# A change to a kernel

A Trainium2 kernel in Tile for eight cores. Each change is traced through the code before it is run; then its result is given, and at the end why.

## The inputs

From the reference program:

~~~python
kernel_name = 'mk_sandwich_d1_jaxref_r8_17b569'
_drawn_inputs = setup_float32
def setup_float32(seed: int=0):
    np.random.seed(seed)
    _w = jnp.asarray
    def _L0_attn_setup():
        import jax, jax.numpy as jnp
        import numpy as np
        K_FACTOR = 0.5
        key = jax.random.key(0)
        k1, k2, k3, k4 = jax.random.split(key, 4)
        B, S, H, I = (1, 256, 512, 1376)
        x = jax.random.normal(k1, (B, S, H), dtype=jnp.float32)
        w_gate = jax.random.normal(k2, (I, H), dtype=jnp.float32) * 0.02
        w_up = jax.random.normal(k3, (I, H), dtype=jnp.float32) * 0.02
        w_down = jax.random.normal(k4, (H, I), dtype=jnp.float32) * 0.02
        return {'x': x, 'w_gate': w_gate, 'w_up': w_up, 'w_down': w_down}
    _L0_attn_in = _L0_attn_setup()
    def _L0_ffn_setup():
        import jax, jax.numpy as jnp
        import numpy as np
        BLOCK = 128
        def weight_dequant(w, scale, block=BLOCK):
            O, I = w.shape
            wb = w.reshape(O // block, block, I // block, block)
            return (wb * scale[:, None, :, None]).reshape(O, I)
        key = jax.random.key(0)
        k1, k2, k3 = jax.random.split(key, 3)
        B, S, D_IN, D_OUT = (4, 256, 512, 512)
        x = jax.random.normal(k1, (B, S, D_IN), dtype=jnp.float32)
        weight = jax.random.normal(k2, (D_OUT, D_IN), dtype=jnp.float32)
        weight_scale = jax.random.uniform(k3, (D_OUT // BLOCK, D_IN // BLOCK), dtype=jnp.float32, minval=0.5, maxval=1.5)
        return {'x': x, 'weight': weight, 'weight_scale': weight_scale}
    _L0_ffn_in = _L0_ffn_setup()
    _d = {'L0_attn_x': _L0_attn_in['x'], 'L0_attn_w_gate': _L0_attn_in['w_gate'], 'L0_attn_w_up': _L0_attn_in['w_up'], 'L0_attn_w_down': _L0_attn_in['w_down'], 'L0_ffn_weight': _L0_ffn_in['weight'], 'L0_ffn_weight_scale': _L0_ffn_in['weight_scale']}
    _x0 = _d['L0_attn_x']
    _d['L0_attn_x'] = jax.random.normal(jax.random.fold_in(jax.random.key(0), 1), (1, 2048, 512), dtype=_x0.dtype)
    del _x0
    return _d
def setup_float32(seed=0):
    import zlib
    import numpy as np
    out = dict(_drawn_inputs(seed))
    spreads = {}
    factors = {}
    for name, (base, spread) in spreads.items():
        noise = np.random.default_rng([zlib.crc32(name.encode()), seed]).standard_normal(out[name].shape)
        drawn = base * np.exp(spread * noise) if base else spread * noise
        out[name] = jnp.asarray(drawn.astype(out[name].dtype))
    for name, factor in factors.items():
        out[name] = (out[name] * factor).astype(out[name].dtype)
    return out
def setup_inputs():
    return {k: jnp.asarray(v).astype(jnp.bfloat16) for k, v in setup_float32(0).items()}
~~~

## The kernel

This version passes the check below.

~~~python
from concourse import mybir
import concourse.bass as bass
from concourse.libnrt import PhysicalAddress, logical_to_physical_core_id, get_dma_mask_from_physical
from concourse.masks import make_identity
F32 = mybir.dt.float32
BF16 = mybir.dt.bfloat16
ACT = mybir.ActivationFunctionType
OP = mybir.AluOpType
H = 512
I = 1376
KEEP = 688
EPS = 1e-5
NIT = 12
CH = [(0, 512), (512, 512), (1024, 352)]
def input_shard_spec():
    return {"L0_attn_x": (None, ("core_a", "core_b", "hbm"), None)}
def kernel(tc, ins, outs):
    nc = tc.nc
    x = ins["L0_attn_x"]
    wg, wu, wd = ins["L0_attn_w_gate"], ins["L0_attn_w_up"], ins["L0_attn_w_down"]
    wf, wsc = ins["L0_ffn_weight"], ins["L0_ffn_weight_scale"]
    out = outs[0]
    with (
        tc.sbuf_pool(name="c", bufs=1) as cp,
        tc.sbuf_pool(name="t2", bufs=2) as tp,
        tc.sbuf_pool(name="st", bufs=4) as sp,
        tc.psum_pool(name="pm", bufs=6) as pm,
        tc.psum_pool(name="pt", bufs=2) as pt,
    ):
        ident = cp.tile([128, 128], BF16, name="ident")
        make_identity(nc, ident[:])
        eps = cp.tile([128, 1], F32, name="eps")
        nc.vector.memset(eps[:], EPS)
        xs = []
        for t in range(2):
            xt = cp.tile([128, H], BF16, name=f"x{t}")
            nc.sync.dma_start(out=xt[:], in_=x[0, t * 128:(t + 1) * 128, :])
            xs.append(xt)
        wgT = cp.tile([128, 4, I], BF16, name="wgT")
        for c0, cn in CH:
            nc.sync.dma_start_transpose(out=wgT[:, :, c0:c0 + cn], in_=wg[c0:c0 + cn, :])
        wuT = cp.tile([128, 4, I], BF16, name="wuT")
        for c0, cn in CH:
            nc.sync.dma_start_transpose(out=wuT[:, :, c0:c0 + cn], in_=wu[c0:c0 + cn, :])
        wdT = cp.tile([128, 11, H], BF16, name="wdT")
        nc.sync.dma_start_transpose(out=wdT[:, 0:10, :], in_=wd[:, 0:1280])
        nc.sync.dma_start_transpose(out=wdT[:, 10:11, :], in_=wd[:, 1248:1376])
        wfT = cp.tile([128, 4, H], BF16, name="wfT")
        nc.sync.dma_start_transpose(out=wfT[:, :, :], in_=wf[:, :])
        sc = cp.tile([128, 4, 4], BF16, name="sc")
        nc.gpsimd.dma_start(out=sc[:], in_=wsc[:, :].unsqueeze(0).to_broadcast([128, 4, 4]))
        wfS = cp.tile([128, 4, 4, 128], BF16, name="wfS")
        for o in range(4):
            for i in range(4):
                nc.gpsimd.tensor_scalar(
                    out=wfS[:, i, o, :], in0=wfT[:, i, o * 128:(o + 1) * 128],
                    scalar1=sc[:, o, i:i + 1], scalar2=1.0, op0=OP.mult, op1=OP.mult)
        def rstd_of(src, tag):
            st = sp.tile([128, 6], F32, name="bst")
            nc.vector.bn_stats(out=st[:], in_=src)
            mv = sp.tile([128, 2], F32, name="mv")
            nc.vector.bn_aggr(out=mv[:], in_=st[:])
            sd = sp.tile([128, 1], F32, name="sd")
            nc.scalar.activation(out=sd[:], in_=mv[:, 1:2], func=ACT.Sqrt, bias=eps[:], scale=1.0)
            rs = sp.tile([128, 1], F32, name="rs")
            nc.vector.reciprocal(out=rs[:], in_=sd[:])
            return mv, rs
        def transpose4(src, dst_fn):
            p = pt.tile([128, 4, 128], BF16, name="ptr")
            for k in range(4):
                nc.tensor.transpose(p[:, k, :], src[:, k * 128:(k + 1) * 128], ident[:])
            nc.vector.tensor_copy(dst_fn, p[:])
        xnT = cp.tile([128, 4, 256], BF16, name="xnT")
        for t in range(2):
            mv, rs = rstd_of(xs[t][:], "x")
            xn = tp.tile([128, H], BF16, name="xn")
            nc.vector.tensor_scalar(out=xn[:], in0=xs[t][:], scalar1=mv[:, 0:1], scalar2=rs[:],
                                    op0=OP.subtract, op1=OP.mult)
            transpose4(xn, xnT[:, :, t * 128:(t + 1) * 128])
        s = []
        key = []
        msum = []
        for t in range(2):
            st_ = cp.tile([128, I], F32, name=f"s{t}")
            kt = cp.tile([128, I], F32, name=f"key{t}")
            ac = cp.tile([128, 4], F32, name=f"ac{t}")
            s.append(st_)
            key.append(kt)
            msum.append(ac)
        for ci, (c0, cn) in enumerate(CH):
            for t in range(2):
                ps = pm.tile([128, 512], F32, name="mm")
                for k in range(4):
                    nc.tensor.matmul(ps[:, :cn], xnT[:, k, t * 128:(t + 1) * 128],
                                     wgT[:, k, c0:c0 + cn], start=(k == 0), stop=(k == 3))
                nc.scalar.activation(out=s[t][:, c0:c0 + cn], in_=ps[:, :cn], func=ACT.Silu)
                nc.scalar.activation(out=key[t][:, c0:c0 + cn], in_=s[t][:, c0:c0 + cn], func=ACT.Abs,
                                     accum_out=msum[t][:, ci:ci + 1])
        steps = []
        thr = []
        thrm = []
        for t in range(2):
            m = cp.tile([128, 1], F32, name=f"m{t}")
            nc.vector.reduce_sum(m[:], msum[t][:, 0:3], axis=mybir.AxisListType.X)
            sv = cp.tile([128, NIT + 1], F32, name=f"sv{t}")
            for k in range(NIT + 1):
                nc.vector.tensor_scalar(out=sv[:, k:k + 1], in0=m[:], scalar1=1.0 / (I * 2.0 ** k), scalar2=None, op0=OP.mult)
            steps.append(sv)
            thr.append(sv[:, 0:1])
        junkd = cp.tile([128, I], BF16, name="junkd")
        junka = cp.tile([128, I], BF16, name="junka")
        for k in range(NIT):
            for t in range(2):
                cnt = sp.tile([128, 1], F32, name=f"cnt{t}")
                if t == 0:
                    nc.vector.tensor_scalar(out=junkd[:], in0=key[t][:], scalar1=thr[t], scalar2=None,
                                            op0=OP.is_lt, op1=OP.add, accum_out=cnt[:])
                    lim = KEEP + 0.5
                else:
                    nc.scalar.activation(out=junka[:], in_=key[t][:], func=ACT.Sign, scale=-1.0,
                                         bias=thr[t], accum_out=cnt[:])
                    lim = 0.5
                lo = sp.tile([128, 1], F32, name=f"lo{t}")
                sub = steps[t][:, k:k + 1] if k == NIT - 1 else steps[t][:, k + 1:k + 2]
                nc.vector.tensor_sub(lo[:], thr[t], sub)
                u = sp.tile([128, 1], F32, name=f"u{t}")
                nc.vector.tensor_scalar(out=u[:], in0=cnt[:], scalar1=lim, scalar2=steps[t][:, k:k + 1],
                                        op0=OP.is_lt, op1=OP.mult)
                nt = sp.tile([128, 1], F32, name=f"thr{t}")
                nc.vector.tensor_add(nt[:], lo[:], u[:])
                thr[t] = nt[:]
        every = cp.tile([128, 8, 2, H], BF16, name="every")
        nc.gpsimd.memset(every[:], 0.0)
        ys = []
        for t in range(2):
            sm = tp.tile([128, I], F32, name="sm")
            nc.vector.scalar_tensor_tensor(out=sm[:], in0=key[t][:], scalar=thr[t], in1=s[t][:],
                                           op0=OP.is_ge, op1=OP.mult)
            hb = tp.tile([128, I], BF16, name="hb")
            for c0, cn in CH:
                ps = pm.tile([128, 512], F32, name="mm")
                for k in range(4):
                    nc.tensor.matmul(ps[:, :cn], xnT[:, k, t * 128:(t + 1) * 128],
                                     wuT[:, k, c0:c0 + cn], start=(k == 0), stop=(k == 3))
                nc.vector.tensor_mul(hb[:, c0:c0 + cn], sm[:, c0:c0 + cn], ps[:, :cn])
            hT = tp.tile([128, 11, 128], BF16, name="hT")
            for g in range(0, 11, 4):
                n = min(4, 11 - g)
                p = pt.tile([128, 4, 128], BF16, name="ptr")
                for j in range(n):
                    b = g + j
                    lo_, w_ = (b * 128, 128) if b < 10 else (1248, 128)
                    nc.tensor.transpose(p[:, j, :], hb[:, lo_:lo_ + w_], ident[:])
                if g + n == 11:
                    nc.scalar.copy(hT[:, g:g + n - 1, :], p[:, :n - 1, :])
                    nc.vector.memset(hT[0:32, 10, :], 0.0)
                    nc.scalar.copy(hT[32:64, 10, :], p[32:64, n - 1, :])
                    nc.scalar.copy(hT[64:128, 10, :], p[64:128, n - 1, :])
                else:
                    nc.scalar.copy(hT[:, g:g + n, :], p[:, :n, :])
            ps = pm.tile([128, 512], F32, name="mm")
            for k in range(11):
                nc.tensor.matmul(ps[:], hT[:, k, :], wdT[:, k, :], start=(k == 0), stop=(k == 10))
            mv, rs = rstd_of(ps[:], "d")
            z = tp.tile([128, H], F32, name="z")
            nc.vector.tensor_scalar(out=z[:], in0=ps[:], scalar1=mv[:, 0:1], scalar2=rs[:],
                                    op0=OP.subtract, op1=OP.mult)
            x1 = tp.tile([128, H], F32, name="x1")
            nc.vector.tensor_add(x1[:], z[:], xs[t][:])
            mv, rs = rstd_of(x1[:], "x1")
            xn = tp.tile([128, H], BF16, name="xn")
            nc.vector.tensor_scalar(out=xn[:], in0=x1[:], scalar1=mv[:, 0:1], scalar2=rs[:],
                                    op0=OP.subtract, op1=OP.mult)
            x1T = tp.tile([128, 4, 128], BF16, name="x1T")
            transpose4(xn, x1T[:])
            ps = pm.tile([128, 512], F32, name="mm")
            for k in range(4):
                nc.tensor.matmul(ps[:], x1T[:, k, :], wfS[:, k, :, :], start=(k == 0), stop=(k == 3))
            mv, rs = rstd_of(ps[:], "f")
            z = tp.tile([128, H], F32, name="z")
            nc.vector.tensor_scalar(out=z[:], in0=ps[:], scalar1=mv[:, 0:1], scalar2=rs[:],
                                    op0=OP.subtract, op1=OP.mult)
            y = cp.tile([128, H], BF16, name=f"y{t}")
            nc.vector.tensor_add(y[:], z[:], x1[:])
            ys.append(y)
        nc.sync.dma_start(out=out[0, 0:256, :].rearrange("(t p) f -> p t f", p=128)[:, 0, :], in_=ys[0][:])
        nc.sync.dma_start(out=out[0, 0:256, :].rearrange("(t p) f -> p t f", p=128)[:, 1, :], in_=ys[1][:])
        with tc.collective(replica_groups=[list(range(8))], shared_outs=[every[:]], sems=1) as cc:
            (recv,) = cc.sems
            for arm in tc.SwitchCoreId([mybir.EngineType.Pool]):
                rank = arm.logical % 8
                base = arm.logical - rank
                masks = {}
                for r in range(8):
                    dst = logical_to_physical_core_id(base, arm.node_id_4)
                    src = logical_to_physical_core_id(base + r, arm.node_id_4)
                    masks[r] = get_dma_mask_from_physical(src, dst)
                if rank:
                    pa = PhysicalAddress.from_phys(dst, node_id=arm.node_id_4)
                    for t in range(2):
                        cc.remote_dma(every[:, rank, t, :], ys[t][:], remote_sem=recv, pid=pa.pnc,
                                      routing_id=pa.rid, dma_engine_mask=masks[rank])
                else:
                    cc.wait_entry_barrier(synchronizes=[])
                    cc.wait_inc(recv, sum(2 * masks[r].bit_count() for r in range(1, 8)), acquire=[every[:]])
        ov = out[0, :, :].rearrange("(r t p) f -> r p t f", p=128, t=2)
        for r in range(1, 8):
            nc.sync.dma_start(out=ov[r], in_=every[:, r, :, :])
~~~

## The check

Each version is built for the chip and then run in the instruction-level simulator with its race detector on. The run must end, and the outputs must be finite and agree with the reference within bounds. A version can fail by a data race, a semaphore race, a deadlock, NaN or inf, wrong values, a read of memory that it has not written, or a refusal by the build. The simulator fills memory that was never written with NaN and refuses most reads of bytes that still belong to an earlier tile. Tile gives a tile its slot at its first write; tiles of one tag take their slots in the order in which the code first writes them, while other ready work may be reordered; a deadlock over slots is found when the kernel is built. The race detector takes semaphore waits and drains, with what follows from them, as order. Queue order serves between TensorE's matmuls and transposes, except in the row-tile case below; on another engine it does not order a compute instruction's write after an earlier compute instruction's read, whatever the distance. It also counts as data races, when nothing orders them, two engines on one PSUM bank and 32-partition quadrant, reads included; two matmuls from different row tiles of one tiling mode into one bank and quadrant; and two Pool instructions in which different Q7 cores both read or both write the same 16 partitions, the cores being counted from each operand's start partition. A wait on an engine's compute instruction covers its earlier compute instructions. Most reads of SBUF or PSUM bytes last written under another tensor's name are refused, padding included.

## Change 1, to the kernel above

~~~diff
--- before.py
+++ after.py
@@ -4,14 +4,17 @@
 from concourse.masks import make_identity
 F32 = mybir.dt.float32
 BF16 = mybir.dt.bfloat16
+F16 = mybir.dt.float16
 ACT = mybir.ActivationFunctionType
 OP = mybir.AluOpType
+ENG = mybir.EngineType
 H = 512
 I = 1376
 KEEP = 688
 EPS = 1e-5
-NIT = 12
+NIT = 10
 CH = [(0, 512), (512, 512), (1024, 352)]
+FW = 86
 def input_shard_spec():
     return {"L0_attn_x": (None, ("core_a", "core_b", "hbm"), None)}
 def kernel(tc, ins, outs):
@@ -24,17 +27,20 @@
         tc.sbuf_pool(name="c", bufs=1) as cp,
         tc.sbuf_pool(name="t2", bufs=2) as tp,
         tc.sbuf_pool(name="st", bufs=4) as sp,
-        tc.psum_pool(name="pm", bufs=6) as pm,
+        tc.psum_pool(name="pm", bufs=4) as pm,
         tc.psum_pool(name="pt", bufs=2) as pt,
+        tc.psum_pool(name="pf", bufs=1) as pf,
     ):
-        ident = cp.tile([128, 128], BF16, name="ident")
-        make_identity(nc, ident[:])
+        warm = cp.tile([128, 512], BF16, name="warm")
+        nc.vector.memset(warm[:], 0.0)
+        scr = cp.tile([128, 1], F32, name="scr")
+        nc.scalar.activation(out=scr[:], in_=warm[:, 0:1], func=ACT.Sqrt)
         eps = cp.tile([128, 1], F32, name="eps")
         nc.vector.memset(eps[:], EPS)
         xs = []
         for t in range(2):
             xt = cp.tile([128, H], BF16, name=f"x{t}")
-            nc.sync.dma_start(out=xt[:], in_=x[0, t * 128:(t + 1) * 128, :])
+            nc.scalar.dma_start(out=xt[:], in_=x[0, t * 128:(t + 1) * 128, :])
             xs.append(xt)
         wgT = cp.tile([128, 4, I], BF16, name="wgT")
         for c0, cn in CH:
@@ -47,162 +53,193 @@
         nc.sync.dma_start_transpose(out=wdT[:, 10:11, :], in_=wd[:, 1248:1376])
         wfT = cp.tile([128, 4, H], BF16, name="wfT")
         nc.sync.dma_start_transpose(out=wfT[:, :, :], in_=wf[:, :])
+        ident = cp.tile([128, 128], BF16, name="ident")
+        make_identity(nc, ident[:])
+        ident16 = cp.tile([128, 128], F16, name="ident16")
+        nc.gpsimd.tensor_copy(ident16[:], ident[:])
         sc = cp.tile([128, 4, 4], BF16, name="sc")
         nc.gpsimd.dma_start(out=sc[:], in_=wsc[:, :].unsqueeze(0).to_broadcast([128, 4, 4]))
+        every = [cp.tile([128, 8, H], BF16, name=f"every{t}") for t in range(2)]
+        for t in range(2):
+            nc.gpsimd.memset(every[t][:].bitcast(F32), 0.0)
+        for _ in range(10):
+            ps = pm.tile([128, 512], F32, name="mm")
+            nc.tensor.matmul(ps[:], warm[:, 0:128], warm[:], start=True, stop=True)
+        def stats(src):
+            st = sp.tile([128, 6], F32, name="bst")
+            nc.vector.bn_stats(out=st[:], in_=src)
+            mv = sp.tile([128, 2], F32, name="mv")
+            nc.vector.bn_aggr(out=mv[:], in_=st[:])
+            rs = sp.tile([128, 1], F32, name="rs")
+            sd = sp.tile([128, 1], F32, name="sd")
+            nc.scalar.activation(out=sd[:], in_=mv[:, 1:2], func=ACT.Sqrt, bias=eps[:], scale=1.0)
+            nc.vector.reciprocal(out=rs[:], in_=sd[:])
+            return mv, rs
+        def normed(src):
+            mv, rs = stats(src)
+            xn = tp.tile([128, H], F16, name="xn")
+            nc.vector.tensor_scalar(out=xn[:], in0=src, scalar1=mv[:, 0:1], scalar2=rs[:],
+                                    op0=OP.subtract, op1=OP.mult)
+            return xn
+        def transpose4(src, dst, copy):
+            p = pt.tile([128, 4, 128], F16, name="ptr")
+            for k in range(4):
+                nc.tensor.transpose(p[:, k, :], src[:, k * 128:(k + 1) * 128], ident16[:])
+            copy(dst, p[:])
+        xnT = []
+        for t in range(2):
+            xT = cp.tile([128, 4, 128], F16, name=f"xnT{t}")
+            transpose4(normed(xs[t][:]), xT[:], nc.scalar.copy)
+            xnT.append(xT)
+        nc.scalar.activation(out=scr[:], in_=xnT[1][:, 0, 0:1], func=ACT.Silu)
+        s = [cp.tile([128, I], F32, name=f"s{t}") for t in range(2)]
+        key = [cp.tile([128, I], F16, name=f"key{t}") for t in range(2)]
+        msum = [cp.tile([128, 4], F32, name=f"ac{t}") for t in range(2)]
+        mask = [cp.tile([128, I], BF16, name=f"mask{t}") for t in range(2)]
+        for ci, (c0, cn) in enumerate(CH):
+            for t in range(2):
+                ps = pm.tile([128, 512], F32, name="mm")
+                for k in range(4):
+                    nc.tensor.matmul(ps[:, :cn], xnT[t][:, k, :], wgT[:, k, c0:c0 + cn],
+                                     start=(k == 0), stop=(k == 3))
+                nc.scalar.activation(out=s[t][:, c0:c0 + cn], in_=ps[:, :cn], func=ACT.Silu)
+                nc.vector.tensor_reduce(out=msum[t][:, ci:ci + 1], in_=s[t][:, c0:c0 + cn], axis=mybir.AxisListType.X,
+                                        op=OP.add, apply_absolute_value=True)
+        for t in range(2):
+            m = sp.tile([128, 1], F32, name=f"m{t}")
+            nc.vector.tensor_add(m[:], msum[t][:, 0:1], msum[t][:, 1:2])
+            m2 = sp.tile([128, 1], F32, name=f"mm{t}")
+            nc.vector.tensor_scalar(out=m2[:], in0=m[:], scalar1=msum[t][:, 2:3], scalar2=1e-30,
+                                    op0=OP.add, op1=OP.max)
+            r = sp.tile([128, 1], F32, name=f"r{t}")
+            nc.vector.reciprocal(out=r[:], in_=m2[:])
+            r2 = sp.tile([128, 1], F32, name=f"rr{t}")
+            nc.vector.tensor_scalar(out=r2[:], in0=r[:], scalar1=float(I), scalar2=None, op0=OP.mult)
+            if t == 0:
+                nc.vector.tensor_scalar(out=key[t][:], in0=s[t][:], scalar1=r2[:], scalar2=None, op0=OP.mult)
+                ki = key[t][:].bitcast(mybir.dt.int16)
+                nc.vector.tensor_scalar(out=ki, in0=ki, scalar1=0x7fff, scalar2=None, op0=OP.bitwise_and)
+            else:
+                nc.scalar.activation(out=key[t][:], in_=s[t][:], func=ACT.Abs, scale=r2[:])
+        rho = [None, None]
+        HALF = I // 2
+        pcs = [cp.tile([128, I], BF16, name=f"p{t}") for t in range(2)]
+        upjobs = [(t, ci) for ci in range(3) for t in range(2)]
+        upps = {}
+        def up_mm(j):
+            t, ci = upjobs[j]
+            c0, cn = CH[ci]
+            ps = pm.tile([128, 512], F32, name="mm")
+            for k in range(4):
+                nc.tensor.matmul(ps[:, :cn], xnT[t][:, k, :], wuT[:, k, c0:c0 + cn],
+                                 start=(k == 0), stop=(k == 3))
+            ub = tp.tile([128, 512], BF16, name="ub")
+            nc.scalar.copy(ub[:, :cn], ps[:, :cn])
+            nc.gpsimd.tensor_mul(pcs[t][:, c0:c0 + cn], s[t][:, c0:c0 + cn], ub[:, :cn])
+        for k in range(NIT):
+            for t in range(2):
+                fold = pf.tile([128, FW], F32, name=f"fold{t}")
+                n = I // FW
+                for h in range(2):
+                    nc.vector.tensor_scalar(
+                        out=mask[t][:, h * HALF:(h + 1) * HALF], in0=key[t][:, h * HALF:(h + 1) * HALF],
+                        scalar1=2.0 ** (k - 1), scalar2=0.5 if k == 0 else rho[t][:],
+                        op0=OP.mult, op1=OP.is_lt)
+                    for j in range(h * n // 2, (h + 1) * n // 2):
+                        nc.tensor.matmul(fold[:], ident[:], mask[t][:, j * FW:(j + 1) * FW],
+                                         start=(j == 0), stop=(j == n - 1))
+                base = sp.tile([128, 1], F32, name=f"base{t}")
+                if k == 0:
+                    nc.vector.memset(base[:], 0.5)
+                else:
+                    nc.vector.tensor_scalar(out=base[:], in0=rho[t][:], scalar1=2.0, scalar2=-0.5,
+                                            op0=OP.mult, op1=OP.add)
+                cnt = sp.tile([128, 1], F32, name=f"cnt{t}")
+                jk = sp.tile([128, FW], BF16, name=f"jk{t}")
+                if t == 0:
+                    nc.vector.tensor_scalar(out=jk[:], in0=fold[:], scalar1=0.0, scalar2=None,
+                                            op0=OP.add, op1=OP.add, accum_out=cnt[:])
+                else:
+                    nc.scalar.activation(out=jk[:], in_=fold[:], func=ACT.Copy, accum_out=cnt[:])
+                nr = sp.tile([128, 1], F32, name=f"rho{t}")
+                nc.vector.scalar_tensor_tensor(out=nr[:], in0=cnt[:], scalar=KEEP + 0.5, in1=base[:],
+                                               op0=OP.is_lt, op1=OP.add)
+                rho[t] = nr
+            if k < 6:
+                up_mm(k)
+        nc.scalar.activation(out=scr[:], in_=key[1][:, 0:1], func=ACT.Sqrt)
         wfS = cp.tile([128, 4, 4, 128], BF16, name="wfS")
         for o in range(4):
             for i in range(4):
                 nc.gpsimd.tensor_scalar(
                     out=wfS[:, i, o, :], in0=wfT[:, i, o * 128:(o + 1) * 128],
                     scalar1=sc[:, o, i:i + 1], scalar2=1.0, op0=OP.mult, op1=OP.mult)
-        def rstd_of(src, tag):
-            st = sp.tile([128, 6], F32, name="bst")
-            nc.vector.bn_stats(out=st[:], in_=src)
-            mv = sp.tile([128, 2], F32, name="mv")
-            nc.vector.bn_aggr(out=mv[:], in_=st[:])
-            sd = sp.tile([128, 1], F32, name="sd")
-            nc.scalar.activation(out=sd[:], in_=mv[:, 1:2], func=ACT.Sqrt, bias=eps[:], scale=1.0)
-            rs = sp.tile([128, 1], F32, name="rs")
-            nc.vector.reciprocal(out=rs[:], in_=sd[:])
-            return mv, rs
-        def transpose4(src, dst_fn):
-            p = pt.tile([128, 4, 128], BF16, name="ptr")
-            for k in range(4):
-                nc.tensor.transpose(p[:, k, :], src[:, k * 128:(k + 1) * 128], ident[:])
-            nc.vector.tensor_copy(dst_fn, p[:])
-        xnT = cp.tile([128, 4, 256], BF16, name="xnT")
-        for t in range(2):
-            mv, rs = rstd_of(xs[t][:], "x")
-            xn = tp.tile([128, H], BF16, name="xn")
-            nc.vector.tensor_scalar(out=xn[:], in0=xs[t][:], scalar1=mv[:, 0:1], scalar2=rs[:],
-                                    op0=OP.subtract, op1=OP.mult)
-            transpose4(xn, xnT[:, :, t * 128:(t + 1) * 128])
-        s = []
-        key = []
-        msum = []
-        for t in range(2):
-            st_ = cp.tile([128, I], F32, name=f"s{t}")
-            kt = cp.tile([128, I], F32, name=f"key{t}")
-            ac = cp.tile([128, 4], F32, name=f"ac{t}")
-            s.append(st_)
-            key.append(kt)
-            msum.append(ac)
-        for ci, (c0, cn) in enumerate(CH):
-            for t in range(2):
-                ps = pm.tile([128, 512], F32, name="mm")
-                for k in range(4):
-                    nc.tensor.matmul(ps[:, :cn], xnT[:, k, t * 128:(t + 1) * 128],
-                                     wgT[:, k, c0:c0 + cn], start=(k == 0), stop=(k == 3))
-                nc.scalar.activation(out=s[t][:, c0:c0 + cn], in_=ps[:, :cn], func=ACT.Silu)
-                nc.scalar.activation(out=key[t][:, c0:c0 + cn], in_=s[t][:, c0:c0 + cn], func=ACT.Abs,
-                                     accum_out=msum[t][:, ci:ci + 1])
-        steps = []
-        thr = []
-        thrm = []
-        for t in range(2):
-            m = cp.tile([128, 1], F32, name=f"m{t}")
-            nc.vector.reduce_sum(m[:], msum[t][:, 0:3], axis=mybir.AxisListType.X)
-            sv = cp.tile([128, NIT + 1], F32, name=f"sv{t}")
-            for k in range(NIT + 1):
-                nc.vector.tensor_scalar(out=sv[:, k:k + 1], in0=m[:], scalar1=1.0 / (I * 2.0 ** k), scalar2=None, op0=OP.mult)
-            steps.append(sv)
-            thr.append(sv[:, 0:1])
-        junkd = cp.tile([128, I], BF16, name="junkd")
-        junka = cp.tile([128, I], BF16, name="junka")
-        for k in range(NIT):
-            for t in range(2):
-                cnt = sp.tile([128, 1], F32, name=f"cnt{t}")
-                if t == 0:
-                    nc.vector.tensor_scalar(out=junkd[:], in0=key[t][:], scalar1=thr[t], scalar2=None,
-                                            op0=OP.is_lt, op1=OP.add, accum_out=cnt[:])
-                    lim = KEEP + 0.5
-                else:
-                    nc.scalar.activation(out=junka[:], in_=key[t][:], func=ACT.Sign, scale=-1.0,
-                                         bias=thr[t], accum_out=cnt[:])
-                    lim = 0.5
-                lo = sp.tile([128, 1], F32, name=f"lo{t}")
-                sub = steps[t][:, k:k + 1] if k == NIT - 1 else steps[t][:, k + 1:k + 2]
-                nc.vector.tensor_sub(lo[:], thr[t], sub)
-                u = sp.tile([128, 1], F32, name=f"u{t}")
-                nc.vector.tensor_scalar(out=u[:], in0=cnt[:], scalar1=lim, scalar2=steps[t][:, k:k + 1],
-                                        op0=OP.is_lt, op1=OP.mult)
-                nt = sp.tile([128, 1], F32, name=f"thr{t}")
-                nc.vector.tensor_add(nt[:], lo[:], u[:])
-                thr[t] = nt[:]
-        every = cp.tile([128, 8, 2, H], BF16, name="every")
-        nc.gpsimd.memset(every[:], 0.0)
         ys = []
         for t in range(2):
-            sm = tp.tile([128, I], F32, name="sm")
-            nc.vector.scalar_tensor_tensor(out=sm[:], in0=key[t][:], scalar=thr[t], in1=s[t][:],
-                                           op0=OP.is_ge, op1=OP.mult)
             hb = tp.tile([128, I], BF16, name="hb")
-            for c0, cn in CH:
-                ps = pm.tile([128, 512], F32, name="mm")
-                for k in range(4):
-                    nc.tensor.matmul(ps[:, :cn], xnT[:, k, t * 128:(t + 1) * 128],
-                                     wuT[:, k, c0:c0 + cn], start=(k == 0), stop=(k == 3))
-                nc.vector.tensor_mul(hb[:, c0:c0 + cn], sm[:, c0:c0 + cn], ps[:, :cn])
             hT = tp.tile([128, 11, 128], BF16, name="hT")
-            for g in range(0, 11, 4):
-                n = min(4, 11 - g)
+            for g, (c0, cn) in enumerate(CH):
+                nc.vector.tensor_scalar(out=mask[t][:, c0:c0 + cn], in0=key[t][:, c0:c0 + cn],
+                                        scalar1=2.0 ** (NIT - 1), scalar2=rho[t][:],
+                                        op0=OP.mult, op1=OP.is_ge)
+                nc.vector.tensor_mul(hb[:, c0:c0 + cn], mask[t][:, c0:c0 + cn], pcs[t][:, c0:c0 + cn])
+                n = min(4, 11 - g * 4)
                 p = pt.tile([128, 4, 128], BF16, name="ptr")
                 for j in range(n):
-                    b = g + j
-                    lo_, w_ = (b * 128, 128) if b < 10 else (1248, 128)
-                    nc.tensor.transpose(p[:, j, :], hb[:, lo_:lo_ + w_], ident[:])
-                if g + n == 11:
-                    nc.scalar.copy(hT[:, g:g + n - 1, :], p[:, :n - 1, :])
-                    nc.vector.memset(hT[0:32, 10, :], 0.0)
-                    nc.scalar.copy(hT[32:64, 10, :], p[32:64, n - 1, :])
-                    nc.scalar.copy(hT[64:128, 10, :], p[64:128, n - 1, :])
+                    b = g * 4 + j
+                    lo_ = b * 128 if b < 10 else 1248
+                    nc.tensor.transpose(p[:, j, :], hb[:, lo_:lo_ + 128], ident[:])
+                if g == 2:
+                    nc.scalar.copy(hT[:, 8:10, :], p[:, :2, :])
+                    nc.gpsimd.memset(hT[0:32, 10, :], 0.0)
+                    nc.scalar.copy(hT[32:64, 10, :], p[32:64, 2, :])
+                    nc.scalar.copy(hT[64:128, 10, :], p[64:128, 2, :])
                 else:
-                    nc.scalar.copy(hT[:, g:g + n, :], p[:, :n, :])
+                    nc.scalar.copy(hT[:, 4 * g:4 * g + 4, :], p[:])
             ps = pm.tile([128, 512], F32, name="mm")
             for k in range(11):
                 nc.tensor.matmul(ps[:], hT[:, k, :], wdT[:, k, :], start=(k == 0), stop=(k == 10))
-            mv, rs = rstd_of(ps[:], "d")
-            z = tp.tile([128, H], F32, name="z")
-            nc.vector.tensor_scalar(out=z[:], in0=ps[:], scalar1=mv[:, 0:1], scalar2=rs[:],
-                                    op0=OP.subtract, op1=OP.mult)
+            mv, rs = stats(ps[:])
+            nm = sp.tile([128, 1], F32, name="nm")
+            nc.vector.scalar_tensor_tensor(out=nm[:], in0=mv[:, 0:1], scalar=-1.0, in1=rs[:],
+                                           op0=OP.mult, op1=OP.mult)
             x1 = tp.tile([128, H], F32, name="x1")
-            nc.vector.tensor_add(x1[:], z[:], xs[t][:])
-            mv, rs = rstd_of(x1[:], "x1")
-            xn = tp.tile([128, H], BF16, name="xn")
-            nc.vector.tensor_scalar(out=xn[:], in0=x1[:], scalar1=mv[:, 0:1], scalar2=rs[:],
-                                    op0=OP.subtract, op1=OP.mult)
-            x1T = tp.tile([128, 4, 128], BF16, name="x1T")
-            transpose4(xn, x1T[:])
+            nc.vector.scalar_tensor_tensor(out=x1[:], in0=ps[:], scalar=rs[:], in1=xs[t][:],
+                                           op0=OP.mult, op1=OP.add)
+            x1T = tp.tile([128, 4, 128], F16, name="x1T")
+            transpose4(normed(x1[:]), x1T[:], nc.scalar.copy)
             ps = pm.tile([128, 512], F32, name="mm")
             for k in range(4):
                 nc.tensor.matmul(ps[:], x1T[:, k, :], wfS[:, k, :, :], start=(k == 0), stop=(k == 3))
-            mv, rs = rstd_of(ps[:], "f")
+            mv, rs = stats(ps[:])
+            cc_ = sp.tile([128, 1], F32, name="cc")
+            nc.vector.scalar_tensor_tensor(out=cc_[:], in0=mv[:, 0:1], scalar=rs[:], in1=nm[:],
+                                           op0=OP.mult, op1=OP.subtract)
             z = tp.tile([128, H], F32, name="z")
-            nc.vector.tensor_scalar(out=z[:], in0=ps[:], scalar1=mv[:, 0:1], scalar2=rs[:],
-                                    op0=OP.subtract, op1=OP.mult)
+            nc.vector.scalar_tensor_tensor(out=z[:], in0=ps[:], scalar=rs[:], in1=x1[:],
+                                           op0=OP.mult, op1=OP.add)
             y = cp.tile([128, H], BF16, name=f"y{t}")
-            nc.vector.tensor_add(y[:], z[:], x1[:])
+            nc.vector.tensor_scalar(out=y[:], in0=z[:], scalar1=cc_[:], scalar2=None, op0=OP.subtract)
             ys.append(y)
-        nc.sync.dma_start(out=out[0, 0:256, :].rearrange("(t p) f -> p t f", p=128)[:, 0, :], in_=ys[0][:])
-        nc.sync.dma_start(out=out[0, 0:256, :].rearrange("(t p) f -> p t f", p=128)[:, 1, :], in_=ys[1][:])
-        with tc.collective(replica_groups=[list(range(8))], shared_outs=[every[:]], sems=1) as cc:
-            (recv,) = cc.sems
-            for arm in tc.SwitchCoreId([mybir.EngineType.Pool]):
-                rank = arm.logical % 8
-                base = arm.logical - rank
-                masks = {}
-                for r in range(8):
+        ov = out[0, :, :].rearrange("(r t p) f -> t p r f", p=128, t=2)
+        for t in range(2):
+            nc.sync.dma_start(out=ov[t][:, 0, :], in_=ys[t][:])
+        with tc.collective(replica_groups=[list(range(8))], shared_outs=[every[0][:], every[1][:]], sems=2) as cc:
+            for t in range(2):
+                recv = cc.sems[t]
+                for arm in tc.SwitchCoreId([ENG.Pool]):
+                    rank = arm.logical % 8
+                    base = arm.logical - rank
                     dst = logical_to_physical_core_id(base, arm.node_id_4)
-                    src = logical_to_physical_core_id(base + r, arm.node_id_4)
-                    masks[r] = get_dma_mask_from_physical(src, dst)
-                if rank:
-                    pa = PhysicalAddress.from_phys(dst, node_id=arm.node_id_4)
-                    for t in range(2):
-                        cc.remote_dma(every[:, rank, t, :], ys[t][:], remote_sem=recv, pid=pa.pnc,
+                    masks = [get_dma_mask_from_physical(logical_to_physical_core_id(base + r, arm.node_id_4), dst)
+                             for r in range(8)]
+                    if rank:
+                        pa = PhysicalAddress.from_phys(dst, node_id=arm.node_id_4)
+                        cc.remote_dma(every[t][:, rank, :], ys[t][:], remote_sem=recv, pid=pa.pnc,
                                       routing_id=pa.rid, dma_engine_mask=masks[rank])
-                else:
-                    cc.wait_entry_barrier(synchronizes=[])
-                    cc.wait_inc(recv, sum(2 * masks[r].bit_count() for r in range(1, 8)), acquire=[every[:]])
-        ov = out[0, :, :].rearrange("(r t p) f -> r p t f", p=128, t=2)
-        for r in range(1, 8):
-            nc.sync.dma_start(out=ov[r], in_=every[:, r, :, :])
+                    else:
+                        if t == 0:
+                            cc.wait_entry_barrier(synchronizes=[])
+                        cc.wait_inc(recv, sum(masks[r].bit_count() for r in range(1, 8)), acquire=[every[t][:]])
+        for t in range(2):
+            nc.sync.dma_start(out=ov[t][:, 1:8, :], in_=every[t][:, 1:8, :])
~~~

### Trace

**Step 1. Hunks in order.**
- Header: `F16`, `ENG` and `FW = 86` are added; `NIT` goes 12 → 10.
- Pools: `pm` 6 → 4 buffers; new `pf`, bufs=1, tags `fold0`, `fold1`.
- Prologue: `warm`, `scr` and an early Sqrt; x loads move to `nc.scalar`; identities come later, with `ident16`; `every` becomes two tiles, zeroed through an F32 view; ten warm-up matmuls on tag `mm`.
- Front norm: F16 `xn`, `ptr`, `xnT{t}`; ScalarE evacuates.
- Gate: `s` F32, absolute sums by `tensor_reduce`, F16 `key` normalised by the row mean.
- Search: half masks, fold matmuls, `rho`, with up products `ub`, `pcs` interleaved.
- Tail: mask times `pcs`, transposes, down product, norms with the mean deferred.
- Collective: two semaphores, one Switch per t, one DMA per t from each sender; stores by t.

**Step 2. PSUM space.** `mm` holds 4 banks, `ptr` 2, `fold0` and `fold1` one each (344 bytes padded to a bank). That is 8 of 8. SBUF shrinks: `key` was 2 × 5504 bytes and is 2 × 2752, and two F32 `sm` buffers go, against `mask`, `pcs`, `ub` and `warm`. The sum is roughly 110 KiB, far from the limit.

**Step 3. Warm-up.** Does anything read unwritten bytes? `nc.vector.memset(warm[:], 0.0)` precedes both the Sqrt and the matmuls. The ten `mm` tiles have no reader, so each slot frees after its write; trips 4 to 9 reuse slots on the same engine in queue order. No wait is left unmet.

**Step 4. Identities.** `make_identity(nc, ident[:])` precedes `nc.gpsimd.tensor_copy(ident16[:], ident[:])`, and the first transpose comes later. The F16 transpose writes F16 into `ptr`; the Trainium skill's PSUM page says transposes write the input dtype uncast. Runs of 128 two-byte elements start at multiples of 256 bytes, so pairs are aligned words. Four transposes sharing a bank are harmless because none accumulates. `hb` later uses BF16 `ident` with a BF16 `ptr`, also matched.

**Step 5. F16 against BF16 matmul.** `xnT[t]` is F16 and `wgT` BF16. The weights are loaded by a separate instruction, and both operands are two-byte floats. The Trainium skill does not state a rule on mixing them. This remains a build risk, though no printed line refuses it.

**Step 6. Gate and key.** `msum` columns 0, 1, 2 are written for ci 0..2, then read as 0:1, 1:2 and scalar 2:3; column 3 is never read. `r2 = I / sum`, so key is |s| over its mean; values stay near ten at most, within F16. For t=0, signed F16 is masked with 0x7fff on an int16 view. Does the immediate survive? The Trainium skill's scalar operand page says raw-bit mode takes an immediate as a raw 32-bit pattern; 0x7fff given as an integer clears exactly the sign bit. How the builder encodes it is not printed. The write covers the same elements it reads, with equal width, so the two-port split does not cross halves. For t=1 Abs with pointer scale gives the same key.

**Step 7. Search by hand.** k=0: `key*0.5 < 0.5`, threshold 1. Base 0.5, so rho is 0.5 or 1.5. k=1: scale 1, threshold 0.5 or 1.5; base is 2·rho − 0.5, and the next rho is 2·rho ± 0.5, a threshold move of ±0.25. k=5: scale 16, move ±0.5/32. k=9: scale 256, and the new rho belongs to scale 512. The final mask uses `2.0 ** (NIT - 1)` = 512, which matches. The direction is also right: cnt below 688.5 raises the threshold, as before.

**Step 8. Fold.** n = 16, HALF = 688 = 8·86. Half 0 runs j 0..7, half 1 j 8..15, the last slice ending at 1376. Start falls on j=0 and stop on j=15. Each entry is at most 16, exact in BF16 `jk`; the sum goes to F32 `cnt`. `fold0` and `fold1` lie in different banks, and no second group opens within either. `fold0` at k+1 waits for the VectorE read, `fold1` for the ScalarE read; each reader depends only on its own matmuls, so bufs=1 makes no cycle.

**Step 9. Precision.** Final resolution is about 1/1024 of the mean, against 1/2048 earlier, and F16 near the median has comparable steps. Roughly one or two of 688 elements per row may be chosen differently, each of threshold magnitude; after the norm that is around a percent of a unit value. Finite and small, though bounds are not printed.

**Step 10. Up products.** `up_mm(k)` for k 0..5 covers all six (t, ci), so every `pcs` column is written before the tail. GpSimd reads `s` and `ub`, both SBUF; only ScalarE touches that PSUM tile. `ub` has two slots with a straightforward consumer.

**Step 11. Tail.** g=2 needs blocks 8, 9 and 1248:1376, all inside columns 1024:1376. `hT[0:32, 10]` is zeroed on GpSimd, and rows 32:128 are copied in two pieces with legal starts. Overlapping columns 1248:1280 therefore count once.

**Step 12. Deferred mean.** `nm` = −mean·rs. Raw x1 = ps·rs + x lacks `nm`, a per-row constant, which the next norm removes. Then cc = mean2·rs2 − nm, and y = ps2·rs2 + x1raw − mean2·rs2 + nm. That equals the old expression. Each scalar_tensor_tensor has at most one PSUM tensor input. `nm`, `mv`, `rs` have four slots, with no fifth write during a needed lifetime.

**Step 13. Table warmers.** Silu reads `xnT[1]` after its copy; Sqrt reads `key[1]`, nonnegative through Abs, so no NaN arises.

**Step 14. Collective.** Can a wait be met by the wrong increments? `recv = cc.sems[t]` separates the streams, and each sender issues one DMA per t. The wait dropped factor 2 to `sum(masks[r].bit_count() ...)`, matching one DMA from each of seven ranks. Rank 0 waits on the entry barrier once, at t=0, before either count; its Pool takes the t=1 arm later. For data, senders need only their own `ys[t]`, so no cycle of data forms. `acquire=[every[t][:]]` covers what the t store reads.

**Step 15. Stores.** `ov[t][:, 0, :]` is [128,512]; `ov[t][:, 1:8, :]` matches `every[t][:, 1:8, :]`. Non-zero ranks read memset zeros. The x loads on the scalar queue are plain; all transposing DMAs stay on sync, one stream.

**Step 16. Weighing.** No fault was followed through. The residual doubts are builder rules for mixed F16/BF16 matmul, the int16 mask immediate, and tolerance at ten bisections. The riskiest new access is the `every[t]` read after a split wait, closed by `cc.wait_inc(recv, sum(masks[r].bit_count() ...), acquire=[every[t][:]])`. The forecast is a pass.

Verdict before the run: it passes the check (chance of passing: 77 in 100).

### Result

The version passed the check.

## Why change 1 passed

A near version deadlocked:

~~~text
concourse.bass_interp.DeadlockException: Deadlock detected!
 Core 0 deadlocked waiting for Sem101 (collective_0_88), sem=80 is_ge 160 in instruction I-6322
 Core 0 deadlocked waiting for Sem97 (barrier_Pool_Activation_PE_DVE_SP_release), sem=0 is_ge 1 in instruction I-5385
~~~

From that version to this one:

~~~diff
--- before.py
+++ after.py
@@ -241,5 +241,5 @@
                         if t == 0:
                             cc.wait_entry_barrier(synchronizes=[])
-                        cc.wait_inc(recv, sum(2 * masks[r].bit_count() for r in range(1, 8)), acquire=[every[t][:]])
+                        cc.wait_inc(recv, sum(masks[r].bit_count() for r in range(1, 8)), acquire=[every[t][:]])
         for t in range(2):
             nc.sync.dma_start(out=ov[t][:, 1:8, :], in_=every[t][:, 1:8, :])
~~~

The place most easily broken is the split of one semaphore into two. The kernel before the change put two sends per rank on one slot and announced `sum(2 * masks[r].bit_count() for r in range(1, 8))`. Here `recv = cc.sems[t]` gives each t its own slot, and each sender issues one `cc.remote_dma` per t. The announced count must therefore halve, and `cc.wait_inc(recv, sum(masks[r].bit_count() for r in range(1, 8)), acquire=[every[t][:]])` does so.

The near version kept the 2. Its message reads `sem=80 is_ge 160`: all seven senders' increments come to 80, and the doubled total asks for 160, which nothing more can supply. The deciding rule comes from the code and the message: the announced total must equal the increments sent to that slot. By default `wait_inc` only declares the count and holds no engine; this core's later reads and writes of `every[t]` wait. I-6322 is therefore likely the store of `every[t][:, 1:8, :]`, though the message does not name it. The second line, on the barrier release, is likely a consequence. Core 0 is the receiver in the `else` arm. A hang on a chip is likely; not run.

The trace in hindsight. The forecast was right, and step 14 decided it: "The wait dropped factor 2" matches one DMA per slot from each of seven ranks. It gave no number; the message shows 80 sent.

Step 2 is false in "roughly 110 KiB": the `c` and `t2` tiles alone sum to 93128 + 25472 = 118600 bytes, about 116 KiB, before the small `st` tiles. The conclusion, far from the limit, stands.

Step 5 (mixed F16 and BF16 operands), step 6 (the 0x7fff immediate) and step 9 (ten bisections) rested on unprinted builder rules or bounds; the pass settles all three for this check only. Step 10's "only ScalarE touches that PSUM tile" holds for reads only, since the TensorE matmuls write it; its conclusion stands. The trace named no fault.

To carry over. When a collective's single semaphore is split into one per piece, recount the increments sent to each slot and set each announced total to that count.
